# A change to a kernel

A Trainium2 kernel in raw Bass. Each change is traced through the code before it is run; then its result is given, and at the end why.

## The inputs

The reference program's inputs, by name, type and shape:

~~~text
x: float32 [4, 512, 512]
ctx_2048: float32 [4, 1024, 512]
mask_BxS2_bk0: bool [4, 1024]
g_xattn: float32 [2]
g_ffn: float32 [2]
L0_ffn_router_w: float32 [8, 512]
L0_ffn_wg: float32 [8, 512, 512]
L0_ffn_wu: float32 [8, 512, 512]
L0_ffn_wd: float32 [8, 512, 512]
L1_xattn_Wq: float32 [512, 512]
L1_xattn_bq: float32 [512]
L1_xattn_Wk: float32 [512, 512]
L1_xattn_bk: float32 [512]
L1_xattn_Wv: float32 [512, 512]
L1_xattn_bv: float32 [512]
L1_xattn_Wo: float32 [512, 512]
L1_xattn_bo: float32 [512]
L1_ffn_w1: float32 [8, 512, 2048]
L1_ffn_b1: float32 [8, 2048]
L1_ffn_w2: float32 [8, 2048, 512]
L1_ffn_b2: float32 [8, 512]
~~~

## The kernel

This version passes the check below. Parts that the changes do not touch are left out, as marked.

~~~python
from contextlib import ExitStack
import concourse.bass as bass
from concourse import mybir
F32 = mybir.dt.float32
BF16 = mybir.dt.bfloat16
ACT = mybir.ActivationFunctionType
ALU = mybir.AluOpType
AX_X = mybir.AxisListType.X
P = 128
B, S, D = 4, 512, 512
T = 1024
KC = D // P
NH, HD = 16, 32
VW = 3 * HD
E = 8
NT = B * S // P
EPS = 1e-5
MAGIC = 1.5 * 2.0 ** 23
DW = D + 8
QD = 4
# ... lines 21 to 26 left out
    w32 = xres[:, 0:3 * QD, :].rearrange("p (s k) d -> p s k d", k=KC)
# ... lines 28 to 34 left out
        sb = lambda name, shape, dt: c.enter_context(nc.sbuf_tensor(name, shape, dt))
        rows32 = sb("c_rows32", [P, 2, QD, D], F32)
        wT = sb("c_wT", [P, 2, 2 * KC, D], BF16)
        bias = sb("c_bias", [P, KC], F32)
        kst = sb("c_kst", [P, 2, 2, 512], BF16)
        vst = sb("c_vst", [P, 2, NH, VW], BF16)
# ... lines 41 to 49 left out
        w_loaded = [sem(f"c_w_loaded{i}") for i in range(3)]
# ... lines 51 to 57 left out
        lo_done = sem("c_lo_done")
        xposed = sem("c_xposed")
        even_copied = sem("c_even_copied")
        odd_copied = sem("c_odd_copied")
        gemm_done = sem("c_gemm_done")
        hi_out = sem("c_hi_out")
        lo_out = sem("c_lo_out")
        ones_set = sem("c_ones_set")
# ... lines 66 to 69 left out
        stats = sb("c_stats", [P, NT, 6], F32)
# ... lines 71 to 103 left out
                def load(j, slot, src):
                    sp.dma_start(rows32[:, slot, :, :], src).then_inc(rows_loaded[slot], 16)
# ... lines 106 to 167 left out
                def split(j, u):
                    act.wait_ge(rows_loaded[j % 2], (j // 2 + 1) * 16)
                    nc.scalar.copy(split_views(j, j % 2, u)[0], rows32[:, j % 2, u, :]).then_inc(hi_done, 1)
                def copy(j, u):
                    act.wait_ge(xposed, j * QD + u + 1)
                    nc.scalar.copy(copy_view(j, u), psT[:, 0, :, :]).then_inc(even_copied, 1)
                def evacuate(q, n):
                    k = n % QD
                    act.wait_ge(gemm_done, q * 8 + n + 1)
                    if n < QD:
                        act.wait_ge(k_stored[k % 2], q * 32 + k // 2 * 16 + 16)
                        nc.scalar.activation(kst[:, k % 2, 0, :], psG[:, k, :], ACT.Identity,
                                             bias=bias[:, k:k + 1]).then_inc(hi_out, 1)
                    else:
                        act.wait_ge(v_stored[k % 2], q * 32 + k // 2 * 16 + 16)
                        nc.scalar.copy(vst[:, k % 2, :, 0:HD],
                                       psG[:, k, :].rearrange("p (h w) -> p h w", h=NH)).then_inc(hi_out, 1)
# ... lines 185 to 223 left out
                def split(j, u):
                    dve.wait_ge(hi_done, j * QD + u + 1)
                    hi, lo = split_views(j, j % 2, u)
                    nc.vector.tensor_tensor(lo, rows32[:, j % 2, u, :], hi, ALU.subtract).then_inc(lo_done, 1)
                def copy(j, u):
                    dve.wait_ge(xposed, j * QD + u + 1)
                    nc.vector.tensor_copy(copy_view(j, u), psT[:, 1, :, :]).then_inc(odd_copied, 1)
                def evacuate(q, n):
                    k = n % QD
                    dve.wait_ge(hi_out, q * 8 + n + 1)
                    if n < QD:
                        nc.vector.scalar_tensor_tensor(kst[:, k % 2, 1, :], psG[:, k, :], bias[:, k:k + 1],
                                                       kst[:, k % 2, 0, :], ALU.add, ALU.subtract).then_inc(lo_out, 1)
                    else:
                        nc.vector.tensor_tensor(vst[:, k % 2, :, HD:2 * HD],
                                                psG[:, k, :].rearrange("p (h w) -> p h w", h=NH),
                                                vst[:, k % 2, :, 0:HD], ALU.subtract).then_inc(lo_out, 1)
# ... lines 241 to 340 left out
def readout_phase(nc, sem, mask, gates, ident, ctxN, ctxT, xres, moments):
    SC = float(D) ** -0.5
    TC = T // P
    with ExitStack() as c:
        sb = lambda name, shape, dt: c.enter_context(nc.sbuf_tensor(name, shape, dt))
# ... lines 346 to 349 left out
        half = sb("a_half", [P, NT], F32)
        veps = sb("a_veps", [P, NT], F32)
        rstd = sb("a_rstd", [P, NT], F32)
        xn = sb("a_xn", [P, D], F32)
# ... lines 354 to 362 left out
        stats = sb("a_stats", [P, NT, 6], F32)
        psS = c.enter_context(nc.psum_tensor("a_psS", [P, 2, T], F32))
        psP = c.enter_context(nc.psum_tensor("a_psP", [P, 2, TC, P], BF16))
        psX = c.enter_context(nc.psum_tensor("a_psX", [P, 2 * KC, P], BF16))
# ... lines 367 to 369 left out
        rstd_ready = sem("a_rstd_ready")
        normed = sem("a_normed")
        xhi_done, xlo_done = sem("a_xhi_done"), sem("a_xlo_done")
        xposed = sem("a_xposed")
# ... lines 374 to 384 left out
        updated = sem("a_updated")
        stats_ready, moments_ready = sem("a_stats_ready"), sem("a_moments_ready")
        with nc.Block() as block:
            @block.sync
            def _(sp):
                sp.dma_start(mask8[:, :, :].rearrange("p b t -> p (b t)"),
                             mask.rearrange("(o b) t -> o (b t)", o=1).to_broadcast([P, B * T])).then_inc(mask_loaded, 16)
            @block.gpsimd
            def _(pool):
                nc.gpsimd.memset(half[:, :], -0.5).then_inc(rstd_ready, 1)
                nc.gpsimd.tensor_scalar(veps[:, :], moments[:, :, 1], EPS, None, ALU.add).then_inc(rstd_ready, 1)
                pool.wait_ge(rstd_ready, 2)
                nc.gpsimd.tensor_tensor(rstd[:, :], veps[:, :], half[:, :], ALU.pow).then_inc(rstd_ready, 1)
# ... lines 398 to 444 left out
            def _(dve):
                def normalise(t):
                    if not (isinstance(t, int) and t == 0):
                        dve.wait_ge(xlo_done, t)
                    nc.vector.tensor_scalar(xn[:, :], xres[:, bass.ds(t, 1), :].rearrange("p o d -> p (o d)"),
                                            moments[:, bass.ds(t, 1), 0], rstd[:, bass.ds(t, 1)],
                                            ALU.subtract, ALU.mult).then_inc(normed, 1)
# ... lines 452 to 473 left out
                def update(t, b):
# ... lines 475 to 524 left out
                for t in range(NT):
                    nc.vector.bn_aggr(moments[:, t, :], stats[:, t, :]).then_inc(moments_ready, 1)
            @block.tensor
            def _(pe):
                def x_transposes(t, par):
# ... lines 530 to 534 left out
                    last.then_inc(xposed, 1)
# ... lines 536 to 555 left out
                def read(t, par, b):
                    pe.wait_ge(p_hi_copied, t + 2)
                    pe.wait_ge(p_lo_copied, t + 2)
                    pe.wait_ge(updated, t + 1)
                    n = 0
                    for ra, rb in ((0, 0), (0, 1), (1, 0)):
                        for k in range(TC):
                            last = nc.tensor.matmul(psR[:, :], pT[:, par, ra * TC + k, :],
                                                    ctxN[:, bass.ds(b * TC + k, 1), rb, :].rearrange("p o d -> p (o d)"),
# ... lines 565 to 581 left out
                    step(2 * i + 1, 1, True, True)
                step(NT - 4, 0, True, True)
# ... lines 584 to 590 stand in the diff
        onesb = sb("r_onesb", [P, P], BF16)
        upper = sb("r_upper", [P, P], BF16)
        rT = sb("r_rT", [P, 2 * KC, E], BF16)
# ... lines 594 to 600 stand in the diff
        rows = sb("r_rows", [P, D], F32)
        rpair = sb("r_rpair", [P, 2, D], BF16)
# ... lines 603 to 606 left out
        psX = c.enter_context(nc.psum_tensor("r_psX", [P, 2, 2 * KC, P], BF16))
# ... lines 608 to 616 left out
        normed, amax_raw, amax_ready, invs_ready, q_ready = (
            sem("r_normed"), sem("r_amax_raw"), sem("r_amax_ready"), sem("r_invs_ready"), sem("r_q_ready"))
        q_cast, x_hi, x_lo, xposed, xcopied, judged = (
# ... lines 620 to 641 left out
        with nc.Block() as block:
            @block.gpsimd
            def _(pool):
# ... lines 645 to 653 left out
                nc.gpsimd.memset(wT[:, E - 2:E, :, :, :, :], 0.0).then_inc(zero_set, 1)
# ... lines 655 to 716 left out
            def _(dve):
                v = nc.vector
                def normalise(t):
                    if t >= 2 * QD:
                        dve.wait_ge(q_ready, t - 2 * QD + 1)
                    v.tensor_scalar(xn[:, t % (2 * QD), :], xres[:, t, :], moments[:, t, 0:1], rstd[:, t:t + 1],
                                    ALU.subtract, ALU.mult).then_inc(normed, 1)
# ... lines 724 to 732 left out
                def low(t):
                    dve.wait_ge(x_hi, t + 1)
                    v.tensor_tensor(xpair[:, t % QD, 1, :], xn[:, t % (2 * QD), :], xpair[:, t % QD, 0, :], ALU.subtract).then_inc(x_lo, 1)
# ... lines 736 to 789 left out
                v.tensor_copy(place[:, :], placef[:, :]).then_inc(placed, 1)
                then(v.tensor_tensor(top[:, :, 0], amax[:, :], amax[:, :], ALU.mult))
                v.tensor_tensor(disp[:, :, D:D + 2].bitcast(F32).rearrange("p t o -> p (t o)"), top[:, :, 0], amax[:, :],
                                ALU.mult).then_inc(placed, 1)
# ... lines 794 to 806 left out
            def _(pe):
                def x_transposes(t):
# ... lines 809 to 814 left out
                    last.then_inc(xposed, 1)
# ... lines 816 to 825 left out
                for r in range(2):
                    for k in range(KC):
                        last = nc.tensor.transpose(psR[:, r * KC + k, :], rpair[:, r, k * P:(k + 1) * P], ident[:, :])
# ... lines 829 to 835 left out
                pe.wait_ge(consts, CONSTS)
                pe.wait_ge(onehot_ready, 1)
# ... lines 838 to 844 stand in the diff
        rows = sb("m_rows", [P, 4, DW], BF16)
        xT = sb("m_xT", [P, 2, KC, P], BF16)
# ... lines 847 to 858 left out
        psX = c.enter_context(nc.psum_tensor("m_psX", [P, 2 * KC, P], BF16))
        psH = c.enter_context(nc.psum_tensor("m_psH", [P, 2 * KC, P], BF16))
        psY = c.enter_context(nc.psum_tensor("m_psY", [P, 2, D], F32))
        loaded = [sem(f"m_loaded{i}") for i in range(4)]
        xposed = sem("m_xposed")
# ... lines 864 to 869 left out
        stored = [sem(f"m_stored{i}") for i in range(2)]
        rows_v = dispatch_dram.rearrange("(n p) d -> n p d", p=P)
        out_v = mixture_dram.rearrange("(n p) d -> n p d", p=P)
        MAIN = (NS - 3) // 2 * 2
        assert NS - 3 == MAIN
        with nc.Block() as block:
            @block.sync
            def _(sp):
                def load(j, slot):
                    sp.wait_ge(xposed, j + 1)
                    sp.wait_ge(coef_ready, j + 1)
                    sp.dma_start(rows[:, slot, :].bitcast(F32), rows_v[bass.ds(j, 1)].rearrange("o p d -> p (o d)")).then_inc(loaded[slot], 16)
                def store(j, par):
                    sp.wait_ge(scaled, j + 3)
                    sp.dma_start(out_v[bass.ds(j, 1)].rearrange("o p d -> p (o d)"), ys[:, par, :]).then_inc(stored[par], 16)
                for i in range(2):
# ... lines 886 to 891 stand in the diff
                        store(4 * i + k, k % 2)
                for j in range((NS - 4) // 4 * 4, NS):
                    if j + 4 < NS:
                        load(j + 4, j % 4)
                    store(j, j % 2)
                for i in range(2):
                    sp.wait_ge(stored[i], 16 * (1 + (NS + 1 - i) // 2))
            @block.scalar
            def _(act):
                def x_copy(j, par):
                    act.wait_ge(xposed, j + 5)
                    act.wait_ge(gated, j + 1)
                    nc.scalar.copy(xT[:, par, :, :], psX[:, 0:KC, :]).then_inc(xcopied, 1)
# ... lines 905 to 914 left out
                def h_copy(j, par):
                    act.wait_ge(hposed, j + 3)
                    act.wait_ge(lowered, j + 1)
                    nc.scalar.copy(hT[:, par, :, :], psH[:, 0:KC, :]).then_inc(hcopied, 1)
# ... lines 919 to 940 left out
            def _(dve):
                v = nc.vector
                def coefficient(j, slot):
                    dve.wait_ge(loaded[slot], j // 4 * 16 + 16)
                    at = bass.ds(j, 1)
                    v.tensor_tensor(coef[:, at], rows[:, slot, D:D + 2].bitcast(F32), scales[:, 0, at], ALU.mult).then_inc(coef_ready, 1)
# ... lines 947 to 988 left out
            def _(pe):
                def x_transposes(j, slot):
                    pe.wait_ge(loaded[slot], j // 4 * 16 + 16)
# ... lines 992 to 994 left out
                    last.then_inc(xposed, 1)
# ... lines 996 to 1030 left out
                gate_and_up(1, 1)
                with pe.Fori(0, (NS - 4) // 4) as i:
                    for k in range(4):
# ... lines 1034 to 1063 stand in the diff
    k_v = keys_dram.rearrange("(b n) r (g h d) t -> b g n r d h t", n=2, g=HG, h=HG)
    v_v = values_dram.rearrange("b (c p) (g n) -> b g p c n", p=P, g=HG)
    bb = bass.ds(b, 1)
    for i, r in enumerate((0, 0, 1)):
        for n in range(2):
            sp.dma_start(kst[i * HD:(i + 1) * HD, g, :, n * 512:(n + 1) * 512],
# ... lines 1070 to 1085 stand in the diff
        pair = sb("q_pair", [P, 4, 2, D], BF16)
        xT = sb("q_xT", [P, 2, 2 * KC, S], BF16)
# ... lines 1088 to 1123 stand in the diff
                for b in range(B):
# ... lines 1125 to 1147 stand in the diff
                        if b > 0:
                            act.wait_ge(stored[k], 16 * b)
# ... lines 1150 to 1213 stand in the diff
                        n = 0
                        for ra, rb in ((0, 0), (0, 1), (1, 0)):
                            for k in range(KC):
                                last = nc.tensor.matmul(psG[:, m, :], wqT[:, ra * KC + k, m * P:(m + 1) * P],
# ... lines 1218 to 1229 stand in the diff
    TC = T // P
    AHEAD, MAXAHEAD = 4, 7
# ... lines 1232 to 1243 stand in the diff
        nrest = sb("t_nrest", [P, G, 4], F32)
        nparts = sb("t_nparts", [P, P // (4 * G), G, 4], BF16)
        nrows = sb("t_nrows", [3 * 4 * G, P], BF16)
        ost = sb("t_ost", [VW, 2, S], F32)
# ... lines 1248 to 1254 stand in the diff
        n1_done, nrest_done, n2_done, n3_done = (sem("t_n1_done"), sem("t_nrest_done"), sem("t_n2_done"), sem("t_n3_done"))
        n_xposed, n_copied = sem("t_n_xposed"), sem("t_n_copied")
        scored, expd = sem("t_scored"), sem("t_expd")
# ... lines 1258 to 1260 left out
        stored = [sem(f"t_stored{i}") for i in range(2)]
# ... lines 1262 to 1289 left out
        def banks_of(place):
            return psM[:, place % 2, :, :]
        def rows_of(g):
            return banks_of(place_of_rows(g))[:, 0, 0:P // 2].bitcast(BF16)
        def wait_free(pe, b, place):
            if isinstance(b, int) and b == 0 and place < 2:
                return
            k, other = divmod(place - 2 - place_of_rows(0), GROUP + 1)
            if other == 0 and not (isinstance(b, int) and b == 0 and k < 0):
                pe.wait_ge(n_copied, b * G + k + 1)
            else:
                m = next(m for m in range(-4, place + 1) if place_of_max(b, m) == place - 2)
                seen = b * 4 * NH + m + 1
                pe.wait_ge(maxed, min(seen, B * 4 * NH) if isinstance(b, int) else seen)
# ... lines 1304 to 1308 left out
            return None
        with nc.Block() as block:
# ... lines 1311 to 1323 stand in the diff
                                 nrows[:, :]).then_inc(max_loaded[g], 16)
                def batch(b):
                    for h in range(NH):
# ... lines 1327 to 1329 left out
                        sp.dma_start(mixed_v[bass.ds(b, 1), h].rearrange("o r d s -> (o r) d s"),
                                     ost[:, h % 2, :]).then_inc(stored[h % 2], 16)
                        if h % G == G - 1 and not (isinstance(b, int) and b == LAST):
                            sp.wait_ge(mixed, (b * NH + h) * 4 + 4 + RING)
# ... lines 1334 to 1341 stand in the diff
                batch(LAST)
                for i in range(2):
                    sp.wait_ge(stored[i], 16 * (B * NH // 2 + 1))
            @block.gpsimd
            def _(pool):
                def halves(b, h, u):
                    head = b * NH + h
                    if u in LO_ON_POOL:
                        before = upto(LO_ON_DVE, head, u)
                        if not (isinstance(before, int) and before == 0):
                            pool.wait_ge(lo_dve, before)
                        pool.wait_ge(expd, head * 8 + 2 * u + 2)
                        nc.gpsimd.tensor_tensor(low[:, slot(h, u), :, :], e32[:, slot(h, u), :, :], upper(h, u),
                                                ALU.subtract).then_inc(lo_pool, 1)
                def max_parts(b, g):
                    k = b * G + g
                    pool.wait_ge(maxed, k * GROUP + GROUP)
                    if not (isinstance(b, int) and b == 0 and g == 0):
                        pool.wait_ge(n_xposed, k)
                    m, zeros = nmax[:, g % 2, :, :], nparts[:, 3, :, :]
                    nc.gpsimd.tensor_tensor(nparts[:, 0, :, :], m, zeros, ALU.subtract).then_inc(n1_done, 1)
                    pool.wait_ge(n1_done, k + 1)
                    nc.gpsimd.tensor_tensor(nrest[:, :, :], m, nparts[:, 0, :, :], ALU.subtract).then_inc(nrest_done, 1)
                    pool.wait_ge(nrest_done, k + 1)
                    nc.gpsimd.tensor_tensor(nparts[:, 1, :, :], nrest[:, :, :], zeros, ALU.subtract).then_inc(n2_done, 1)
                    pool.wait_ge(n2_done, k + 1)
                    nc.gpsimd.tensor_tensor(nparts[:, 2, :, :], nrest[:, :, :], nparts[:, 1, :, :],
                                            ALU.subtract).then_inc(n3_done, 1)
# ... lines 1370 to 1514 left out
def output_phase(nc, mixed_dram, rsum_dram, bv, bo, ident, xres, woT, x3_dram, gates, xeT, prefetch):
# ... lines 1516 to 1520 left out
    with ExitStack() as c:
        sb = lambda name, shape, dt: c.enter_context(nc.sbuf_tensor(name, shape, dt))
        sem = lambda name: c.enter_context(nc.semaphore(name))
# ... lines 1524 to 1528 left out
        half = sb("o_half", [P, NT], F32)
        stats = sb("o_stats", [P, NT, 6], F32)
        mom = sb("o_mom", [P, NT, 2], F32)
        veps = sb("o_veps", [P, NT], F32)
        rstd = sb("o_rstd", [P, NT], F32)
        xn = sb("o_xn", [P, 4, D], F32)
        xpair = sb("o_xpair", [P, 4, 2, D], BF16)
        psG = c.enter_context(nc.psum_tensor("o_psG", [P, 4, D], F32))
        psX = c.enter_context(nc.psum_tensor("o_psX", [P, 2, 2 * KC, P], BF16))
        consts_loaded = sem("o_consts_loaded")
        parts_loaded = [sem(f"o_parts_loaded{i}") for i in range(2)]
        half_set = sem("o_half_set")
# ... lines 1541 to 1545 left out
        projected, updated = sem("o_projected"), sem("o_updated")
        stats_ready, mom_ready, veps_ready, rstd_ready = sem("o_stats_ready"), sem("o_mom_ready"), sem("o_veps_ready"), sem("o_rstd_ready")
        normed, hi_done, lo_done, xposed = sem("o_normed"), sem("o_hi_done"), sem("o_lo_done"), sem("o_xposed")
        even_copied, odd_copied = sem("o_even_copied"), sem("o_odd_copied")
        stored = sem("o_stored")
# ... lines 1551 to 1553 left out
                def load(b):
                    if b >= 2:
                        sp.wait_ge(c_lo, (b - 1) * KC)
                    for r in range(2):
                        sp.dma_start(parts[:, b % 2, r, :, :], parts_v[b, r]).then_inc(parts_loaded[b % 2], 16)
# ... lines 1559 to 1659 left out
                def normalise(b):
                    dve.wait_ge(rstd_ready, b + 1)
                    for t in range(b * QD, (b + 1) * QD):
                        if t >= 4:
                            dve.wait_ge(lo_done, t - 3)
                        nc.vector.tensor_scalar(xn[:, t % 4, :], xres[:, t, :], mom[:, t, 0:1], rstd[:, t:t + 1],
                                                ALU.subtract, ALU.mult).then_inc(normed, 1)
# ... lines 1667 to 1703 left out
                def transposes(b):
                    for t in range(b * QD, (b + 1) * QD):
                        pe.wait_ge(lo_done, t + 1)
                        if t >= 2:
                            pe.wait_ge((even_copied, odd_copied)[t % 2], t // 2)
                        for r in range(2):
                            for k in range(KC):
                                last = nc.tensor.transpose(psX[:, t % 2, r * KC + k, :], xpair[:, t % 4, r, k * P:(k + 1) * P],
                                                           ident[:, :])
                        last.then_inc(xposed, 1)
# ... lines 1714 to 1718 left out
def expert_phase(nc, w1, b1, w2, b2, ident, x3_dram, gates, xeT, piece, w1_loaded, xres, out):
    F = w1.shape[2]
    FC = F // P
    G = FC // 2
# ... lines 1723 to 1730 left out
    with ExitStack() as c:
        sb = lambda name, shape, dt: c.enter_context(nc.sbuf_tensor(name, shape, dt))
        sem = lambda name: c.enter_context(nc.semaphore(name))
# ... lines 1734 to 1754 left out
        based, updated = sem("e_based"), sem("e_updated")
        lowered = sem("e_lowered")
        stored = sem("e_stored")
# ... lines 1758 to 1765 left out
        with nc.Block() as block:
# ... lines 1767 to 1855 left out
            def _(dve):
# ... lines 1857 to 1872 left out
                def update(e):
                    dve.wait_ge(stored, e * 32 + 32)
                    dve.wait_ge(lowered, e * W + 2 * W)
                    for m in range(2):
                        dve.wait_ge(based, e * 2 + m + 3)
                        nc.vector.scalar_tensor_tensor(outs[:, m, :], psO[:, m, :], gates[:, 3:4], base[:, m, :],
                                                       ALU.mult, ALU.add).then_inc(updated, 1)
# ... lines 1880 to 1904 left out
            def _(pe):
# ... lines 1906 to 1920 left out
                def lower(e, k):
                    if k == 0:
                        pe.wait_ge(updated, e * 2 + 2)
# ... lines 1924 to 1945 left out
def flamingo_kernel(nc, a, out):
    dram = lambda name, shape, dt: nc.dram_tensor(name, shape, dt, kind="Internal").ap()
    keys_dram = dram("keys", (B * 2, 2, D, T // 2), BF16)
    queries_dram = dram("queries", (B, 2, D, S), BF16)
    mixed_dram = dram("mixed", (B, 3, D, S), F32)
    dispatch_dram = dram("dispatch", ((NT + E - 1) * P, DW // 2), F32)
    mixture_dram = dram("mixture", ((NT + E - 1) * P, D), F32)
    rsum_dram = dram("rsum", (B, NH, S), F32)
    x3_dram = dram("x3", (NT * P, D), F32)
    values_dram = dram("values", (B, T, NH * VW), BF16)
    wt_dram = dram("ternary", (E, P, 3, 2, KC, D // 2), BF16)
    used = []
    def sem(name):
        used.append(nc.alloc_semaphore(name))
        return used[-1]
    with ExitStack() as c:
        ident = c.enter_context(nc.sbuf_tensor("ident", [P, P], BF16))
        xres = c.enter_context(nc.sbuf_tensor("xres", [P, NT, D], F32))
        moments = c.enter_context(nc.sbuf_tensor("moments", [P, NT, 2], F32))
        gates = c.enter_context(nc.sbuf_tensor("gates", [P, 4], F32))
        means = c.enter_context(nc.sbuf_tensor("means", [P, E, 3], F32))
        with ExitStack() as early:
            ctxN = early.enter_context(nc.sbuf_tensor("ctxN", [P, B * T // P, 2, D], BF16))
            ctxT = early.enter_context(nc.sbuf_tensor("ctxT", [P, 2 * KC, B * T], BF16))
            context_phase(nc, sem, a["ctx_2048"], a["L1_xattn_Wk"], a["L1_xattn_bk"], a["L1_xattn_Wv"],
# ... lines 1971 to 2013 stand in the diff
def kernel(**inputs):
    import numpy as np
# ... lines 2016 to 2020 left out
    for name in _INS:
        a = np.ascontiguousarray(inputs[name])
        arrays["in_" + name] = a
        aps[name] = nc.dram_tensor("in_" + name, a.shape, my.dt.from_np(a.dtype), kind="ExternalInput").ap()
# ... lines 2025 to 2028 left out
~~~

## The check

Each version is built for the chip and then run in the instruction-level simulator with its race detector on. The run must end, and the outputs must be finite and agree with the reference within bounds. A version can fail by a data race, a semaphore race, a deadlock, NaN or inf, wrong values, a read of memory that it has not written, or a refusal by the build. The simulator fills memory that was never written with NaN and refuses most reads of bytes that still belong to an earlier tile.

## Change 1, to the kernel above

~~~diff
--- before.py
+++ after.py
@@ -584,7 +584,7 @@
                 step(NT - 3, 1, False, True)
                 step(NT - 2, 0, False, False)
                 step(NT - 1, 1, False, False)
-def router_phase(nc, sem, router_w, wt_dram, means, ident, xres, moments, wT, scales, expert_of, place, dispatch_dram):
+def router_phase(nc, sem, router_w, wt_dram, means, ident, xres, moments, qw32, wT, scales, expert_of, place, dispatch_dram):
     NS = NT + E - 1
     with ExitStack() as c:
         sb = lambda name, shape, dt: c.enter_context(nc.sbuf_tensor(name, shape, dt))
@@ -594,7 +594,7 @@
         half = sb("r_half", [P, NT], F32)
         veps = sb("r_veps", [P, NT], F32)
         rstd = sb("r_rstd", [P, NT], F32)
-        xn = sb("r_xn", [P, 2 * QD, D], F32)
+        xn = qw32[:, :, :, :].rearrange("p i u d -> p (i u) d")
         q32 = sb("r_q32", [P, QD, D], F32)
         xpair = sb("r_xpair", [P, QD, 2, D], BF16)
         xT = sb("r_xT", [P, 2, 2 * KC, P], BF16)
@@ -838,7 +838,7 @@
                 cols = onehotb[:, :, :].rearrange("p t e -> p (t e)")
                 nc.tensor.matmul(psC[:, 0, 0:P], upper[:, :], cols, start=True, stop=True)
                 nc.tensor.matmul(psC[:, 1, 0:P], onesb[:, :], cols, start=True, stop=True).then_inc(counted, 1)
-def mixture_phase(nc, sem, ident, wT, scales, expert_of, dispatch_dram, mixture_dram):
+def mixture_phase(nc, sem, ident, wT, scales, expert_of, dispatch_dram, mixture_dram, prefetch):
     NS = NT + E - 1
     with ExitStack() as c:
         sb = lambda name, shape, dt: c.enter_context(nc.sbuf_tensor(name, shape, dt))
@@ -886,6 +886,7 @@
                     sp.sem_inc(stored[i], 16)
                 for j in range(4):
                     load(j, j)
+                prefetch(sp)
                 with sp.Fori(0, (NS - 4) // 4) as i:
                     for k in range(4):
                         load(4 * i + k + 4, k)
@@ -1034,30 +1035,6 @@
                         step(4 * i + k, k % 2, 3, (k + 3) % 4)
                 for j in range((NS - 4) // 4 * 4, NS):
                     step(j, j % 2, NS - 1 - j, (j + 3) % 4)
-def gather_phase(nc, sem, place, gates, mixture_dram, xres, moments):
-    with ExitStack() as c:
-        sb = lambda name, shape, dt: c.enter_context(nc.sbuf_tensor(name, shape, dt))
-        rows = sb("g_rows", [P, NT, D], F32)
-        stats = sb("g_stats", [P, NT, 6], F32)
-        fetched = [sem(f"g_fetched{i}") for i in range(NT)]
-        updated, stats_ready, moments_ready = sem("g_updated"), sem("g_stats_ready"), sem("g_moments_ready")
-        with nc.Block() as block:
-            @block.gpsimd
-            def _(pool):
-                for t in range(NT):
-                    nc.gpsimd.indirect_dma_start(rows[:, t, :], None, mixture_dram[:, :],
-                                                 bass.IndirectOffsetOnAxis(place[:, t:t + 1], 0)).then_inc(fetched[t], 16)
-            @block.vector
-            def _(dve):
-                for t in range(NT):
-                    dve.wait_ge(fetched[t], 16)
-                    nc.vector.scalar_tensor_tensor(xres[:, t, :], rows[:, t, :], gates[:, 2:3], xres[:, t, :],
-                                                   ALU.mult, ALU.add).then_inc(updated, 1)
-                    dve.wait_ge(updated, t + 1)
-                    nc.vector.bn_stats(stats[:, t, :], xres[:, t, :]).then_inc(stats_ready, 1)
-                dve.wait_ge(stats_ready, NT)
-                for t in range(NT):
-                    nc.vector.bn_aggr(moments[:, t, :], stats[:, t, :]).then_inc(moments_ready, 1)
 HG = 4
 KV_LOADS = 7
 def load_keys_values(sp, b, g, keys_dram, values_dram, kst, vst, kv_loaded):
@@ -1070,16 +1047,29 @@
                          k_v[bb, g, n, r].rearrange("o d h t -> d (o h) t")).then_inc(kv_loaded[g], 16)
     sp.dma_start(vst[:, g, :, :, :].rearrange("p c h w -> p c (h w)"),
                  v_v[bb, g].rearrange("o p c n -> p (o c) n")).then_inc(kv_loaded[g], 16)
-def query_phase(nc, wq, bq, wo, queries_dram, ident, xres, moments, woT, kst, ones_set, prefetch):
+def load_queries(sp, b, g, queries_dram, qst, loaded):
+    q_v = queries_dram.rearrange("b r (g h d) s -> b g r d h s", g=HG, h=HG)
+    for i, r in enumerate((0, 1, 0)):
+        sp.dma_start(qst[i * HD:(i + 1) * HD, g, :, :],
+                     q_v[bass.ds(b, 1), g, r].rearrange("o d h s -> d (o h) s")).then_inc(loaded[g], 16)
+def load_query_weights(sp, wq, wo, w32, w_loaded):
+    for i, w in enumerate((wq, wo)):
+        sp.dma_start(w32[:, i, :, :], w.rearrange("(u p) d -> p u d", p=P)).then_inc(w_loaded[i], 16)
+def query_phase(nc, place, gates, mixture_dram, w32, w_loaded, bq, queries_dram, ident, xres, woT, kst, ones_set,
+                prefetch, prefetch_queries):
     queries_v = queries_dram.rearrange("b r (c p) s -> b c p r s", p=P)
-    NTILE = 2 * QD + NT
+    NWT = 2 * QD
+    NTILE = NWT + NT
     with ExitStack() as c:
         sb = lambda name, shape, dt: c.enter_context(nc.sbuf_tensor(name, shape, dt))
         sem = lambda name: c.enter_context(nc.semaphore(name))
-        w32 = sb("q_w32", [P, 2, QD, D], F32)
+        NR = 3 * QD
+        rows = sb("q_rows", [P, NR, D], F32)
         bias = sb("q_bias", [P, KC], F32)
         wqT = sb("q_wqT", [P, 2 * KC, D], BF16)
-        half = sb("q_half", [P, NT], F32)
+        half = sb("q_half", [P, QD], F32)
+        stats = sb("q_stats", [P, NT, 6], F32)
+        mom = sb("q_mom", [P, NT, 2], F32)
         veps = sb("q_veps", [P, NT], F32)
         rstd = sb("q_rstd", [P, NT], F32)
         xn = sb("q_xn", [P, 4, D], F32)
@@ -1088,36 +1078,52 @@
         qst = sb("q_qst", [P, 4, 2, S], BF16)
         psX = c.enter_context(nc.psum_tensor("q_psX", [P, 2, 2 * KC, P], BF16))
         psG = c.enter_context(nc.psum_tensor("q_psG", [P, 4, 512], F32))
-        w_loaded = [sem(f"q_w_loaded{i}") for i in range(2)]
+        fetched = [sem(f"q_fetched{i}") for i in range(NT)]
         bias_loaded = sem("q_bias_loaded")
-        rstd_ready = sem("q_rstd_ready")
+        half_set = sem("q_half_set")
+        updated, stats_ready, mom_ready, veps_ready, rstd_ready = (
+            sem("q_updated"), sem("q_stats_ready"), sem("q_mom_ready"), sem("q_veps_ready"), sem("q_rstd_ready"))
         normed = sem("q_normed")
         hi_done, lo_done = sem("q_hi_done"), sem("q_lo_done")
         xposed = sem("q_xposed")
-        even_copied, odd_copied = sem("q_even_copied"), sem("q_odd_copied")
+        copied = sem("q_copied")
         gemm_done = sem("q_gemm_done")
         hi_out, lo_out = sem("q_hi_out"), sem("q_lo_out")
         stored = [sem(f"q_stored{i}") for i in range(4)]
         def source(n):
-            return w32[:, n // QD, n % QD, :] if n < 2 * QD else xn[:, n % 4, :]
+            return w32[:, n // QD, n % QD, :] if n < NWT else xn[:, n % 4, :]
         def target(n):
-            if n < 2 * QD:
+            if n < NWT:
                 return (wqT, woT)[n // QD][:, :, n % QD * P:(n % QD + 1) * P]
-            t = n - 2 * QD
+            t = n - NWT
             return xT[:, t // QD % 2, :, t % QD * P:(t % QD + 1) * P]
+        def tiles_of(b):
+            return range(NWT + b * QD, NWT + (b + 1) * QD)
         with nc.Block() as block:
             @block.gpsimd
             def _(pool):
-                nc.gpsimd.memset(half[:, :], -0.5).then_inc(rstd_ready, 1)
-                nc.gpsimd.tensor_scalar(veps[:, :], moments[:, :, 1], EPS, None, ALU.add).then_inc(rstd_ready, 1)
-                pool.wait_ge(rstd_ready, 2)
-                nc.gpsimd.tensor_tensor(rstd[:, :], veps[:, :], half[:, :], ALU.pow).then_inc(rstd_ready, 1)
-                pool.wait_ge(rstd_ready, 3)
+                def gather(t):
+                    if t >= NR:
+                        pool.wait_ge(updated, t - NR + 1)
+                    nc.gpsimd.indirect_dma_start(rows[:, t % NR, :], None, mixture_dram[:, :],
+                                                 bass.IndirectOffsetOnAxis(place[:, t:t + 1], 0)).then_inc(fetched[t], 16)
+                def deviations(b):
+                    q = slice(b * QD, (b + 1) * QD)
+                    pool.wait_ge(veps_ready, b + 1)
+                    nc.gpsimd.tensor_tensor(rstd[:, q], veps[:, q], half[:, :], ALU.pow).then_inc(rstd_ready, 1)
+                nc.gpsimd.memset(half[:, :], -0.5).then_inc(half_set, 1)
+                for t in range(NR):
+                    gather(t)
+                pool.wait_ge(half_set, 1)
+                deviations(0)
+                for t in range(NR, NT):
+                    gather(t)
+                for b in range(1, B):
+                    deviations(b)
+                pool.wait_ge(rstd_ready, B)
                 nc.gpsimd.memset(kst[3 * HD:, :, :, :], 1.0).then_inc(ones_set, 1)
             @block.sync
             def _(sp):
-                for i, w in enumerate((wq, wo)):
-                    sp.dma_start(w32[:, i, :, :], w.rearrange("(u p) d -> p u d", p=P)).then_inc(w_loaded[i], 16)
                 sp.dma_start(bias[:, :], bq.rearrange("(c p) -> p c", p=P),
                              allow_slow_non_contiguous=True).then_inc(bias_loaded, 16)
                 prefetch(sp)
@@ -1125,23 +1131,27 @@
                     for k in range(KC):
                         sp.wait_ge(lo_out, b * KC + k + 1)
                         sp.dma_start(queries_v[b, k], qst[:, k, :, :]).then_inc(stored[k], 16)
+                    if b == 1:
+                        for k in range(KC):
+                            sp.wait_ge(stored[k], 16 * (b + 1))
+                        prefetch_queries(sp)
                 for k in range(KC):
                     sp.wait_ge(stored[k], 16 * B)
             @block.scalar
             def _(act):
                 def split(n):
-                    if n < 2 * QD:
+                    if n < NWT:
                         act.wait_ge(w_loaded[n // QD], 16)
                     else:
-                        act.wait_ge(normed, n - 2 * QD + 1)
+                        act.wait_ge(normed, n - NWT + 1)
                     if n >= 4:
                         act.wait_ge(xposed, n - 3)
                     nc.scalar.copy(pair[:, n % 4, 0, :], source(n)).then_inc(hi_done, 1)
                 def copy(n):
                     act.wait_ge(xposed, n + 1)
-                    if n >= 4 * QD:
-                        act.wait_ge(gemm_done, ((n - 2 * QD) // QD - 1) * KC)
-                    nc.scalar.copy(target(n), psX[:, 0, :, :]).then_inc(even_copied, 1)
+                    if n >= NWT + 2 * QD:
+                        act.wait_ge(gemm_done, ((n - NWT) // QD - 1) * KC)
+                    nc.scalar.copy(target(n), psX[:, n % 2, :, :]).then_inc(copied, 1)
                 def evacuate(b):
                     for k in range(KC):
                         act.wait_ge(gemm_done, b * KC + k + 1)
@@ -1150,64 +1160,78 @@
                         nc.scalar.activation(qst[:, k, 0, :], psG[:, k, :], ACT.Identity,
                                              bias=bias[:, k:k + 1]).then_inc(hi_out, 1)
                 act.wait_ge(bias_loaded, 16)
-                for n in range(NTILE):
+                for n in range(NWT):
                     split(n)
-                    if n >= 2 and n % 2 == 0:
+                    if n >= 2:
                         copy(n - 2)
-                    if n >= 4 * QD - 1 and n % QD == 3:
-                        evacuate((n - 4 * QD + 1) // QD)
-                copy(NTILE - 2)
+                copy(NWT - 2)
+                copy(NWT - 1)
+                for b in range(B):
+                    for n in tiles_of(b):
+                        split(n)
+                    for n in tiles_of(b):
+                        copy(n)
+                    if b >= 1:
+                        evacuate(b - 1)
                 evacuate(B - 1)
             @block.vector
             def _(dve):
-                def normalise(t):
-                    if t >= 4:
-                        dve.wait_ge(lo_done, t + 2 * QD - 3)
-                    nc.vector.tensor_scalar(xn[:, t % 4, :], xres[:, t, :], moments[:, t, 0:1], rstd[:, t:t + 1],
-                                            ALU.subtract, ALU.mult).then_inc(normed, 1)
-                def split(n):
+                def update(b):
+                    q = range(b * QD, (b + 1) * QD)
+                    for t in q:
+                        dve.wait_ge(fetched[t], 16)
+                        nc.vector.scalar_tensor_tensor(xres[:, t, :], rows[:, t % NR, :], gates[:, 2:3], xres[:, t, :],
+                                                       ALU.mult, ALU.add).then_inc(updated, 1)
+                        dve.wait_ge(updated, t + 1)
+                        nc.vector.bn_stats(stats[:, t, :], xres[:, t, :]).then_inc(stats_ready, 1)
+                    for t in q:
+                        dve.wait_ge(stats_ready, t + 1)
+                        nc.vector.bn_aggr(mom[:, t, :], stats[:, t, :]).then_inc(mom_ready, 1)
+                    dve.wait_ge(mom_ready, (b + 1) * QD)
+                    q = slice(b * QD, (b + 1) * QD)
+                    nc.vector.tensor_scalar(veps[:, q], mom[:, q, 1], EPS, None, ALU.add).then_inc(veps_ready, 1)
+                def normalise(b):
+                    dve.wait_ge(rstd_ready, b + 1)
+                    for t in range(b * QD, (b + 1) * QD):
+                        if t >= 4:
+                            dve.wait_ge(lo_done, t + NWT - 3)
+                        nc.vector.tensor_scalar(xn[:, t % 4, :], xres[:, t, :], mom[:, t, 0:1], rstd[:, t:t + 1],
+                                                ALU.subtract, ALU.mult).then_inc(normed, 1)
+                def low(n):
                     dve.wait_ge(hi_done, n + 1)
                     nc.vector.tensor_tensor(pair[:, n % 4, 1, :], source(n), pair[:, n % 4, 0, :],
                                             ALU.subtract).then_inc(lo_done, 1)
-                def copy(n):
-                    dve.wait_ge(xposed, n + 1)
-                    if n >= 4 * QD:
-                        dve.wait_ge(gemm_done, ((n - 2 * QD) // QD - 1) * KC)
-                    nc.vector.tensor_copy(target(n), psX[:, 1, :, :]).then_inc(odd_copied, 1)
                 def evacuate(b):
                     for k in range(KC):
                         dve.wait_ge(hi_out, b * KC + k + 1)
                         nc.vector.scalar_tensor_tensor(qst[:, k, 1, :], psG[:, k, :], bias[:, k:k + 1],
                                                        qst[:, k, 0, :], ALU.add, ALU.subtract).then_inc(lo_out, 1)
                 dve.wait_ge(bias_loaded, 16)
-                for n in range(NTILE):
-                    split(n)
-                    if n == 2:
-                        dve.wait_ge(rstd_ready, 3)
-                    if n >= 2 and n + 2 < NTILE and n - 6 + 2 * QD < NTILE and n - 2 < 4:
-                        normalise(n - 2)
-                    if n >= 2 * QD and n - 4 < NT:
-                        normalise(n - 4)
-                    if n >= 2 and n % 2 == 1:
-                        copy(n - 2)
-                    if n >= 4 * QD - 1 and n % QD == 3:
-                        evacuate((n - 4 * QD + 1) // QD)
-                copy(NTILE - 1)
+                for n in range(NWT):
+                    low(n)
+                update(0)
+                for b in range(B):
+                    normalise(b)
+                    for n in tiles_of(b):
+                        low(n)
+                    if b + 1 < B:
+                        update(b + 1)
+                    if b >= 1:
+                        evacuate(b - 1)
                 evacuate(B - 1)
             @block.tensor
             def _(pe):
                 def transposes(n):
                     pe.wait_ge(lo_done, n + 1)
                     if n >= 2:
-                        pe.wait_ge((even_copied, odd_copied)[n % 2], n // 2)
+                        pe.wait_ge(copied, n - 1)
                     for r in range(2):
                         for k in range(KC):
                             last = nc.tensor.transpose(psX[:, n % 2, r * KC + k, :], pair[:, n % 4, r, k * P:(k + 1) * P],
                                                        ident[:, :])
                     last.then_inc(xposed, 1)
                 def gemm(b):
-                    pe.wait_ge(even_copied, 2 * b + 6)
-                    pe.wait_ge(odd_copied, 2 * b + 6)
+                    pe.wait_ge(copied, NWT + (b + 1) * QD)
                     for m in range(KC):
                         if b > 0:
                             pe.wait_ge(lo_out, (b - 1) * KC + m + 1)
@@ -1218,12 +1242,13 @@
                                                         xT[:, b % 2, rb * KC + k, :], start=(n == 0), stop=(n == 3 * KC - 1))
                                 n += 1
                         last.then_inc(gemm_done, 1)
-                for n in range(NTILE):
+                for n in range(NWT):
                     transposes(n)
-                    if n >= 4 * QD - 1 and n % QD == 3:
-                        gemm((n - 4 * QD + 1) // QD)
-                gemm(B - 1)
-def attention_phase(nc, queries_dram, keys_dram, values_dram, mixed_dram, ident, kst, vst, kv_loaded, ones_set):
+                for b in range(B):
+                    for n in tiles_of(b):
+                        transposes(n)
+                    gemm(b)
+def attention_phase(nc, queries_dram, keys_dram, values_dram, mixed_dram, ident, qst, loaded, kst, vst, kv_loaded, ones_set):
     SC = float(HD) ** -0.5
     KR, AR = 3 * HD, 3 * HD + 3
     G = HG
@@ -1232,12 +1257,10 @@
     RING = 8
     LO_ON_POOL = (0, 2)
     NLD = 3
-    q_v = queries_dram.rearrange("b r (g h d) s -> b g r d h s", g=G, h=G)
     mixed_v = mixed_dram.rearrange("b r (h d) s -> b h r d s", h=NH)
     with ExitStack() as c:
         sb = lambda name, shape, dt: c.enter_context(nc.sbuf_tensor(name, shape, dt))
         sem = lambda name: c.enter_context(nc.semaphore(name))
-        qst = sb("t_qst", [AR, G, G, S], BF16)
         e32 = sb("t_e32", [P, RING, 2, S], F32)
         low = sb("t_low", [P, RING, 2, S], BF16)
         nmax = sb("t_nmax", [P, 2, G, 4], F32)
@@ -1248,7 +1271,6 @@
         psM = c.enter_context(nc.psum_tensor("t_psM", [P, 2, 2, 512], F32))
         psE = c.enter_context(nc.psum_tensor("t_psE", [P, 2, S], F32))
         psO = c.enter_context(nc.psum_tensor("t_psO", [P, 2, S], F32))
-        loaded = [sem(f"t_loaded{i}") for i in range(G)]
         max_loaded = [sem(f"t_max_loaded{i}") for i in range(G)]
         zeros_set = sem("t_zeros_set")
         max_scored, maxed = sem("t_max_scored"), sem("t_maxed")
@@ -1311,13 +1333,8 @@
             @block.sync
             def _(sp):
                 def load(b, g):
-                    bb = bass.ds(b, 1)
-                    def put(dst, src):
-                        sp.dma_start(dst, src).then_inc(loaded[g], 16)
-                    for i, r in enumerate((0, 1, 0)):
-                        put(qst[i * HD:(i + 1) * HD, g, :, :], q_v[bb, g, r].rearrange("o d h s -> d (o h) s"))
-                    if not (isinstance(b, int) and b == 0):
-                        load_keys_values(sp, b, g, keys_dram, values_dram, kst, vst, kv_loaded)
+                    load_queries(sp, b, g, queries_dram, qst, loaded)
+                    load_keys_values(sp, b, g, keys_dram, values_dram, kst, vst, kv_loaded)
                 def put_max(b, g):
                     sp.wait_ge(n_copied, b * G + g + 1)
                     sp.dma_start(qst[KR:AR, g, :, :].rearrange("r h (u s) -> r (h u) s", u=4),
@@ -1334,8 +1351,6 @@
                             load(b + 1, h // G)
                 for i in range(2):
                     sp.sem_inc(stored[i], 16)
-                for g in range(G):
-                    load(0, g)
                 put_max(0, 0)
                 with sp.Fori(0, LAST) as b:
                     batch(b)
@@ -1971,43 +1986,52 @@
                           keys_dram, values_dram, ident, ctxN, ctxT, a["x"], xres, moments,
                           a["g_xattn"], a["g_ffn"], gates, (a["L0_ffn_wg"], a["L0_ffn_wu"], a["L0_ffn_wd"]), wt_dram, means)
             readout_phase(nc, sem, a["mask_BxS2_bk0"], gates, ident, ctxN, ctxT, xres, moments)
-        with ExitStack() as moe:
-            wT = moe.enter_context(nc.sbuf_tensor("wT", [P, E, 3, 2, KC, D // 2], BF16))
-            scales = moe.enter_context(nc.sbuf_tensor("scales", [P, 2, NT + E - 1], F32))
-            expert_of = moe.enter_context(nc.sbuf_tensor("expert_of", [P, NT + E - 1], mybir.dt.int32))
-            place = moe.enter_context(nc.sbuf_tensor("place", [P, NT], mybir.dt.int32))
-            router_phase(nc, sem, a["L0_ffn_router_w"], wt_dram, means, ident, xres, moments,
-                         wT, scales, expert_of, place, dispatch_dram)
-            mixture_phase(nc, sem, ident, wT, scales, expert_of, dispatch_dram, mixture_dram)
-            gather_phase(nc, sem, place, gates, mixture_dram, xres, moments)
-        nc.clear_and_free_semaphores(used)
-        nc.all_engine_barrier()
-        with ExitStack() as late:
-            woT = late.enter_context(nc.sbuf_tensor("woT", [P, 2 * KC, D], BF16))
-            with ExitStack() as slots:
-                kst = slots.enter_context(nc.sbuf_tensor("kst", [3 * HD + 3, HG, HG, T], BF16))
-                vst = slots.enter_context(nc.sbuf_tensor("vst", [P, HG, T // P, HG, VW], BF16))
-                ones_set = slots.enter_context(nc.semaphore("ones_set"))
-                kv_loaded = [slots.enter_context(nc.semaphore(f"kv_loaded{i}")) for i in range(HG)]
-                def prefetch(sp):
-                    for g in range(HG):
-                        load_keys_values(sp, 0, g, keys_dram, values_dram, kst, vst, kv_loaded)
-                query_phase(nc, a["L1_xattn_Wq"], a["L1_xattn_bq"], a["L1_xattn_Wo"], queries_dram, ident, xres, moments, woT,
-                            kst, ones_set, prefetch)
-                attention_phase(nc, queries_dram, keys_dram, values_dram, mixed_dram, ident, kst, vst, kv_loaded, ones_set)
-            xeT = late.enter_context(nc.sbuf_tensor("xeT", [P, 2 * KC, E, B * S // E], BF16))
-            F = a["L1_ffn_w1"].shape[2]
-            piece = late.enter_context(nc.sbuf_tensor("piece", [P, KC, F], F32))
-            piece_loaded = [late.enter_context(nc.semaphore(f"piece_loaded{i}")) for i in range(KC)]
-            def prefetch_w1(sp):
-                for p in range(KC):
-                    sp.dma_start(piece[:, p, :].rearrange("p (k f) -> p k f", k=KC),
-                                 a["L1_ffn_w1"][0, :, p * D:(p + 1) * D].rearrange("(k p) f -> p k f", p=P)
-                                 ).then_inc(piece_loaded[p], 16)
-            output_phase(nc, mixed_dram, rsum_dram, a["L1_xattn_bv"], a["L1_xattn_bo"], ident, xres, woT,
-                         x3_dram, gates, xeT, prefetch_w1)
-            expert_phase(nc, a["L1_ffn_w1"], a["L1_ffn_b1"], a["L1_ffn_w2"], a["L1_ffn_b2"], ident, x3_dram, gates, xeT,
-                         piece, piece_loaded, xres, out)
+        late = c.enter_context(ExitStack())
+        woT = late.enter_context(nc.sbuf_tensor("woT", [P, 2 * KC, D], BF16))
+        with ExitStack() as slots:
+            place = slots.enter_context(nc.sbuf_tensor("place", [P, NT], mybir.dt.int32))
+            qw32 = slots.enter_context(nc.sbuf_tensor("qw32", [P, 2, QD, D], F32))
+            qw_loaded = [slots.enter_context(nc.semaphore(f"qw_loaded{i}")) for i in range(2)]
+            def prefetch_query_weights(sp):
+                load_query_weights(sp, a["L1_xattn_Wq"], a["L1_xattn_Wo"], qw32, qw_loaded)
+            with ExitStack() as moe:
+                wT = moe.enter_context(nc.sbuf_tensor("wT", [P, E, 3, 2, KC, D // 2], BF16))
+                scales = moe.enter_context(nc.sbuf_tensor("scales", [P, 2, NT + E - 1], F32))
+                expert_of = moe.enter_context(nc.sbuf_tensor("expert_of", [P, NT + E - 1], mybir.dt.int32))
+                router_phase(nc, sem, a["L0_ffn_router_w"], wt_dram, means, ident, xres, moments, qw32,
+                             wT, scales, expert_of, place, dispatch_dram)
+                mixture_phase(nc, sem, ident, wT, scales, expert_of, dispatch_dram, mixture_dram, prefetch_query_weights)
+            nc.clear_and_free_semaphores(used)
+            nc.all_engine_barrier()
+            qst = slots.enter_context(nc.sbuf_tensor("qst", [3 * HD + 3, HG, HG, S], BF16))
+            kst = slots.enter_context(nc.sbuf_tensor("kst", [3 * HD + 3, HG, HG, T], BF16))
+            vst = slots.enter_context(nc.sbuf_tensor("vst", [P, HG, T // P, HG, VW], BF16))
+            ones_set = slots.enter_context(nc.semaphore("ones_set"))
+            q_loaded = [slots.enter_context(nc.semaphore(f"q_loaded{i}")) for i in range(HG)]
+            kv_loaded = [slots.enter_context(nc.semaphore(f"kv_loaded{i}")) for i in range(HG)]
+            def prefetch(sp):
+                for g in range(HG):
+                    load_keys_values(sp, 0, g, keys_dram, values_dram, kst, vst, kv_loaded)
+            def prefetch_queries(sp):
+                for g in range(HG):
+                    load_queries(sp, 0, g, queries_dram, qst, q_loaded)
+            query_phase(nc, place, gates, mixture_dram, qw32, qw_loaded, a["L1_xattn_bq"], queries_dram, ident, xres, woT,
+                        kst, ones_set, prefetch, prefetch_queries)
+            attention_phase(nc, queries_dram, keys_dram, values_dram, mixed_dram, ident, qst, q_loaded, kst, vst, kv_loaded,
+                            ones_set)
+        xeT = late.enter_context(nc.sbuf_tensor("xeT", [P, 2 * KC, E, B * S // E], BF16))
+        F = a["L1_ffn_w1"].shape[2]
+        piece = late.enter_context(nc.sbuf_tensor("piece", [P, KC, F], F32))
+        piece_loaded = [late.enter_context(nc.semaphore(f"piece_loaded{i}")) for i in range(KC)]
+        def prefetch_w1(sp):
+            for p in range(KC):
+                sp.dma_start(piece[:, p, :].rearrange("p (k f) -> p k f", k=KC),
+                             a["L1_ffn_w1"][0, :, p * D:(p + 1) * D].rearrange("(k p) f -> p k f", p=P)
+                             ).then_inc(piece_loaded[p], 16)
+        output_phase(nc, mixed_dram, rsum_dram, a["L1_xattn_bv"], a["L1_xattn_bo"], ident, xres, woT,
+                     x3_dram, gates, xeT, prefetch_w1)
+        expert_phase(nc, a["L1_ffn_w1"], a["L1_ffn_b1"], a["L1_ffn_w2"], a["L1_ffn_b2"], ident, x3_dram, gates, xeT,
+                     piece, piece_loaded, xres, out)
 _INS = ['x', 'ctx_2048', 'mask_BxS2_bk0', 'g_xattn', 'g_ffn', 'L0_ffn_router_w', 'L0_ffn_wg', 'L0_ffn_wu',
         'L0_ffn_wd', 'L1_xattn_Wq', 'L1_xattn_bq', 'L1_xattn_Wk', 'L1_xattn_bk', 'L1_xattn_Wv', 'L1_xattn_bv',
         'L1_xattn_Wo', 'L1_xattn_bo', 'L1_ffn_w1', 'L1_ffn_b1', 'L1_ffn_w2', 'L1_ffn_b2']
~~~

### Trace

1. Diff in order.
 - Router: `xn` becomes a view of `qw32` ([P,2,4,512] F32, seen as [P,8,512]).
 - Mixture: SP calls `prefetch(sp)` after the first four loads.
 - `gather_phase` is removed.
 - New `load_queries` and `load_query_weights`.
 - Query phase: gathers into `rows` (12 slots), computes statistics per batch, copies `psX` on ACT alone with one `copied`, and calls `prefetch_queries` after b == 1.
 - Attention: `qst` and `loaded` come from outside, and batch 0 loads are removed.
 - Top level: `woT`, `place`, `qw32`, `qw_loaded` are made before the moe stack. `qst`, `kst`, `vst` follow it.

2. Router view. `r_xn` was [P,8,512] F32, 16 KiB, and `"p i u d -> p (i u) d"` gives the same shape with contiguous merged dims. `normalise` writes `xn[:, t % 8, :]` and `low` reads it there. Slots and waits are unchanged, so only the storage moved.

3. Mixture prefetch. Can the weight DMA overwrite `xn` while the router reads it? `router_phase` is a separate Block that is emitted completely before `mixture_phase`. The same boundary already protects stack storage reused between phases. Each `qw_loaded[i]` gets 16 from one DMA of [P,4,512], and ACT's first weight split waits for 16. The clear concerns `used`; `qw_loaded` comes from `nc.semaphore` and is not in that list, so an outstanding load does not meet the clear. Closed.

4. SBUF, query phase, in KiB: `xres` 32, `woT` 8, `qw32` 16, `qst` 16, `kst` 32, `vst` 24, `rows` 24, `wqT` 8, `xn` 8, `pair` 8, `xT` 16, `q_qst` 8. That is 200, plus about 1.3 of small tensors, against the 208 or so that the Trainium skill's SBUF page gives as usable. Attention: 128 carried in, then `e32` 32, `low` 16, `ost` 4 and under 1 of small ones, about 181. The router grows by `woT` (8) alone: large tensors are 152 held over, `q32` 8, `xpair` 8, `xT` 4, `rows` and `rpair` 4, `disp` about 16.25, near 192 before the small ones. Some of its declarations are left out. Mixture grows by 24, from 128 of large held tensors to 152, and its remaining tensors are partly left out; nothing printed reaches the limit. PSUM in the query phase is 2 + 4 banks, as before.

5. Gathers. Who writes `mixture_dram` first? Mixture's SP ends with `sp.wait_ge(stored[i], 16 * (1 + (NS + 1 - i) // 2))`, and `place` is from the router; both precede this Block. t = 0..11 fill slots 0..11 without a wait. t = 12 reuses slot 0 and waits `updated` ≥ 1, the operation that read `rows[:, 0]`. t = 15 waits 4. Each `fetched[t]` has one DMA and a wait for 16. No shared count.

6. Could Pool and DVE wait on each other? Pool issues 12 gathers, then `deviations(0)` waits `veps_ready` 1. DVE does `low(0..7)`, then `update(0)` with tiles 0..3, already issued, and raises `veps_ready`. Pool then needs `updated` 1..4, all from `update(0)`. Tiles 12..15 are wanted only by `update(3)`. Pool makes `deviations(1..3)` as `update(1..3)` end. No cycle. `half` is now [P,4] and matches `veps[:, q]`; `half_set` covers its memset.

7. Statistics. `update` waits `updated` t+1 before `bn_stats`, `stats_ready` t+1 before `bn_aggr`, and `mom_ready` (b+1)*4 before `veps`. The Trainium skill's VectorE page warns that same-engine read-after-write needs a semaphore; each one has it. `normalise(b)` waits `rstd_ready` b+1, which one Pool operation per batch raises in order, and reads `mom`, not `moments`. All operands are written.

8. `xn` reuse: t = 4 waits `lo_done` 9, which is `low(8)`, after `hi_done` 9, so both readers of slot 0 are finished. t = 15 waits 20, `low(19)`. DVE issued those lows earlier in its own program, so there is no hang.

9. ACT, PE and DVE on weights. ACT at n = 4: `split(4)` waits `xposed` 1; copies 0 and 1 were issued. `copy(4)` at n = 6 needs `xposed` 5, and `transposes(4)` waits `copied` 3 from copies 0..2, issued before it. `copy(7)` needs `xposed` 8, and `transposes(7)` waits `copied` 6, copies 0..5. Tile n reuses `psX` half n % 2 only after copy n-2: `copied` ≥ n-1. Each half is 8*128*2 = 2 KiB, one bank. ACT may read bf16 from PSUM, and the target shape is [P,8,128].

10. Batches. b = 0: `split(8..11)` needs `xposed` up to 8 and `normed` 4, with no dependence on copy 8. `transposes(10)` waits `copied` 9, supplied after the splits. `gemm(0)` waits `copied` 12. b = 1: `split(15)` waits `xposed` 12, complete once ACT has passed `copy(11)`. ACT `evacuate(0)` follows `copy(15)`, and DVE `evacuate(0)` follows `update(2)`; `gemm(1)` waits `copied` 16 and then `lo_out` 1..4. Does `update(2)` need anything from `gemm(1)`? It needs gathered tiles 8..11 only. b = 2: `copy(16)` rewrites `xT` half 0 after `gemm_done` 4, and PE reaches `transposes(16)` after `gemm(1)`, already satisfied. b = 3: `copy(20)` waits 8 while PE has finished `gemm(1)`; `evacuate(2)` precedes the final `evacuate(3)`. The order holds through the end.

11. Query prefetch. Could it read `queries_dram` before the data land? After b == 1 SP waits every `stored[k]` ≥ 32, exactly two DMAs of 16, and the third store is not yet issued. The loads read batch 0; stores of b = 2 and 3 touch other batches. ACT's b = 2 `evacuate` waits 32 as well, and no one in this Block waits on SP's prefetch. `qst` rows 0..95 are written here, rows 96..98 by `put_max`, under a different semaphore.

12. Attention counts. Each `q_loaded[g]` receives 3*16 for batch 0, as the removed `load(0, g)` did. Later `load(b + 1, ...)` has b+1 ≥ 1, so its unconditional key and value load equals the old condition. `kv_loaded` for batch 0 still comes from `prefetch`. Consumer waits are left out, but the increments they see are unchanged.

13. Stack order: moe closes before `qst`, `kst`, `vst` open, then slots closes before `xeT`, last in, first out. Removed `moments` output has no later reader printed: output uses `o_mom`. Semaphore totals fall by gather's 19 in `used` and rise by two.

14. Forecast: no fault found. The riskiest new access is the early read of `queries_dram`, closed by `sp.wait_ge(stored[k], 16 * (b + 1))`; the remaining doubt lies in space of phases whose declarations are partly left out.

Verdict before the run: it passes the check (chance of passing: 86 in 100).

### Result

The version passed the check.

## Why change 1 passed

A near version failed with a data race:

~~~text
RaceCondition: Serialization hazard (Pool instruction with Q7 core 6 writing SBUF partitions 96-111 then Pool instruction with Q7 core 0 writing SBUF partitions 96-111): the earlier instruction is Pool instruction #114 and engine Pool is only synchronized with Pool instructions through #113 when the current instruction issues; two Q7 cores both reading, or both writing, the same 16 SBUF partitions at the same time can corrupt data and hang the Pool engine (seen on trn2 hardware). Make the Pool engine wait for the earlier instruction's completion before it issues the current one.
Earlier instruction:
[cut]
~~~

From that version to this one:

~~~diff
--- before.py
+++ after.py
@@ -1121,4 +1121,5 @@
                 for b in range(1, B):
                     deviations(b)
+                pool.wait_ge(rstd_ready, B)
                 nc.gpsimd.memset(kst[3 * HD:, :, :, :], 1.0).then_inc(ones_set, 1)
             @block.sync
~~~

The place most easily broken is the end of the Pool block. `deviations(b)` issues a Pool `tensor_tensor` writing `rstd[:, q]` on all 128 partitions, so Q7 core 6 writes partitions 96-111. Next comes `nc.gpsimd.memset(kst[3 * HD:, :, :, :], 1.0)`. Its start is 3 * 32 = 96, and cores are counted from the operand's start, so core 0 serves 96-98, inside the same 16 partitions.

The rule comes from the message: two Q7 cores must not both read or both write the same 16 SBUF partitions at once, even in different tensors. The Trainium skill's GPSIMD page adds that consecutive Pool instructions are no barrier between cores.

`pool.wait_ge(rstd_ready, B)` keeps it right. Each of the four `deviations` adds 1, so the value 4 is reached only when the last has completed. The near version lacks just that line and reports core 6, then core 0, writing 96-111. Instruction #114 is likely the last `deviations`, since the message cuts the pair off. Before the change, `pool.wait_ge(rstd_ready, 3)` did this work; the rewrite removed it and put the new wait in its place.

The remaining orders, such as `copied`, `fetched` and `stored[k]`, close as traced.

On a chip. No chip run of this version is shown, and a pass in the simulator leaves that open.

The trace in hindsight. The forecast was right, but no step decided this risk. Step 6 followed Pool for deadlock only and stopped at "Pool makes `deviations(1..3)`"; the following wait and memset were never examined, and step 14 named another access as riskiest. Step 13 is false: "rise by two". The query phase gains 18 (16 `fetched`, five new names, less two `w_loaded` and one for the merged `copied`); outside it come two `qw_loaded` and four `q_loaded`, while attention loses four. Of the other figures, 200 KiB, `lo_done` 9 and 20, and `copied` 12 and 16 hold. Steps 4, 12 and 13 rested partly on left-out lines, and step 4's `disp` size on a guess; the pass settles those space and consumer doubts for the build and simulator.

To carry over. When a rewrite of a Pool block moves or replaces a wait, check each Pool instruction whose operand starts at a nonzero partition against the Pool instructions before and after it: count Q7 cores from each start, and find the completion wait or an explicit drain between them.
